# A change to a kernel

A Trainium2 kernel in Tile. Each change is traced through the code before it is run; then its result is given, and at the end why.

## The inputs

From the reference program:

~~~python
kernel_name = 'mk_recurrent_d4_jaxref_r8_984bf0'
~~~

The reference program's inputs, by name, type and shape:

~~~text
L0_attn_x: float32 [1, 2048, 128]
L0_attn_Wq: float32 [128, 128]
L0_attn_bq: float32 [128]
L0_attn_Wk: float32 [128, 128]
L0_attn_bk: float32 [128]
L0_attn_Wv: float32 [128, 128]
L0_attn_bv: float32 [128]
L0_attn_Wo: float32 [128, 128]
L0_attn_bo: float32 [128]
L0_ffn_weight: float32 [128, 128]
L0_ffn_aux_weight1: float32 [128, 128]
L0_ffn_aux_weight2: float32 [128, 128]
L0_ffn_bias: float32 [128]
L1_attn_Wq: float32 [128, 128]
L1_attn_bq: float32 [128]
L1_attn_Wk: float32 [128, 128]
L1_attn_bk: float32 [128]
L1_attn_Wv: float32 [128, 128]
L1_attn_bv: float32 [128]
L1_ffn_router_weight: float32 [32, 128]
L1_ffn_e_score_bias: float32 [32]
L1_ffn_gate_up_proj: float32 [32, 128, 128]
L1_ffn_down_proj: float32 [32, 128, 64]
L1_ffn_shared_gate_w: float32 [128, 128]
L1_ffn_shared_up_w: float32 [128, 128]
L1_ffn_shared_down_w: float32 [128, 128]
L2_attn_W_qkv: float32 [384, 128]
L2_attn_b_qkv: float32 [384]
L2_ffn_Wg: float32 [128, 24]
L2_ffn_W1: float32 [24, 128, 512]
L2_ffn_b1: float32 [24, 512]
L2_ffn_W2: float32 [24, 512, 128]
L2_ffn_b2: float32 [24, 128]
L2_ffn_ln_hid_w: float32 [4, 512]
L2_ffn_ln_hid_b: float32 [4, 512]
L2_ffn_ln_out_w: float32 [128]
L2_ffn_ln_out_b: float32 [128]
L3_attn_qw: float32 [128, 128]
L3_attn_kw: float32 [128, 128]
L3_attn_vw: float32 [128, 128]
L3_attn_ow: float32 [128, 128]
L3_ffn_Wr: float32 [128, 8]
L3_ffn_br: float32 [8]
L3_ffn_W1: float32 [8, 128, 512]
L3_ffn_b1: float32 [8, 512]
L3_ffn_W2: float32 [8, 512, 128]
L3_ffn_b2: float32 [8, 128]
~~~

## The kernel

This version passes the check below. Parts that the changes do not touch are left out, as marked.

~~~python
import math
from contextlib import ExitStack, contextmanager
import concourse.bass as bass
import concourse.tile as tile
from concourse import mybir
from concourse.masks import make_identity
from concourse._compat import with_exitstack
F32 = mybir.dt.float32
FR = mybir.dt.float32r
BF16 = mybir.dt.bfloat16
F16 = mybir.dt.float16
I32 = mybir.dt.int32
# ... lines 13 to 18 left out
P = 128
T = 2048
NT = T // P
CH = 512
NCH = T // CH
TPC = CH // P
NH = 16
HD = 8
VW = HD + 1
# ... lines 28 to 35 stand in the diff
COLS2 = [f"{n}{c}_{f}" for n in "wb" for c in range(4) for f in range(4)]
ROWS = (("L0_attn_bv", P), ("L0_attn_bo", P), ("L0_ffn_bias", P), ("L1_attn_bv", P), ("L1_ffn_e_score_bias", 32),
# ... lines 38 to 40 left out
class Net:
    def __init__(self, ctx, tc, io, out):
        self.tc, self.nc, self.io, self.out = tc, tc.nc, io, out
        self.ctx = ctx
        self.phase, self.phases = None, 0
        nc = self.nc
        pool = lambda name, bufs, **kw: ctx.enter_context(tc.tile_pool(name=name, bufs=bufs, **kw))
# ... lines 48 to 50 left out
        self.dram = pool("dram", 1, space=DRAM)
        self.ps_m = pool("ps_m", 1, space=PSUM)
        self.banks({"s": 4})
        self.x = self.state.tile([P, NT, P], F32, name="x")
# ... lines 55 to 58 left out
    def load_constants(self):
        nc, io = self.nc, self.io
# ... lines 61 to 64 left out
        rows = self.const.tile([P, total], F32, name="rows")
        nc.sync.dma_start(rows, io["rows"].partition_broadcast(P))
        self.row, at = {}, 0
        for n, w in ROWS:
            self.row[n] = rows[:, at : at + w]
            at += w
    @staticmethod
    def zip(*streams):
        at = [[0.0, i, s] for i, s in enumerate(streams)]
        while at:
            now = min(at)
            took = next(now[2], None)
            if took is None:
                at.remove(now)
            else:
                now[0] += took
# ... lines 81 to 85 left out
    def banks(self, tags):
        if self.phase:
            self.phase.close()
        self.phase = ExitStack()
        self.phases += 1
        self.ps_s = self.phase.enter_context(self.tc.tile_pool(name=f"ps_s{self.phases}", bufs=1, space=PSUM))
        self.ps_bufs = tags
    def psum_s(self, name, tag="s"):
        return self.ps_s.tile([P, CH], F32, tag=tag, name=name, bufs=self.ps_bufs[tag])
    def psum_m(self, name, tag="f"):
        if tag in self.ps_bufs:
            return self.psum_s(name, tag)
        return self.ps_m.tile([P, CH], F32, tag=tag, name=name, bufs=2 if tag == "f" else 1)
    def load(self, pool, name, shape, src):
        t = pool.tile(shape, F32, name=name)
        self.nc.sync.dma_start(t, src)
        return t
# ... lines 103 to 115 left out
    def layernorm(self, tag, dst, src, n, eps=1e-5):
# ... lines 117 to 124 left out
        for i in range(n):
            nc.vector.tensor_scalar(dst[:, i, :], src[:, i, :], mv[:, i, 0:1], rs[:, i : i + 1],
# ... lines 127 to 129 left out
    def norm_chunk(self, layer, c, pool, tag="f"):
        nc = self.nc
        xn = pool.tile([P, TPC, P], F32, tag="xn", name=f"xn{layer}_{c}", bufs=2 if layer in (0, 2) else 1)
        xnT = pool.tile([P, CH], F32, tag="xnT", name=f"xnT{layer}_{c}", bufs=2 if layer == 0 else 1)
        self.layernorm(layer, xn, self.xc(c), TPC)
        pt = self.psum_m(f"xnt{layer}_{c}", tag)
        for i in range(TPC):
            nc.tensor.transpose(pt[:, i * P : (i + 1) * P], xn[:, i, :], self.ident)
        nc.scalar.copy(xnT, pt)
        return xn, xnT
    def tokens_matmul(self, name, xnT, w, n=P, tag="f"):
        ps = self.psum_m(name, tag)
        for i in range(TPC):
            self.nc.tensor.matmul(ps[:, i * n : (i + 1) * n], xnT[:, i * P : (i + 1) * P], w, start=True, stop=True)
        return ps[:, : TPC * n].rearrange("p (t f) -> p t f", f=n)
# ... lines 145 to 170 left out
    def gather(self, dst, src, idx):
        self.nc.gpsimd.indirect_dma_start(
            out=dst, out_offset=None, in_=src, in_offset=bass.IndirectOffsetOnAxis(ap=idx, axis=0))
    def tri_mask(self, pool, name, below, above):
        m = pool.tile([P, P], F32, name=name)
        self.nc.gpsimd.memset(m, below)
# ... lines 177 to 183 stand in the diff
        self.hp_p = pool("probs", probs)
# ... lines 185 to 192 stand in the diff
        self.head_sel = hp.tile([P, NH], BF16, name=f"head_sel{layer}")
        self.qd = self.dram.tile([P, 4, T], F32, name=f"qd{layer}")
        self.kd = self.dram.tile([P, 4, T], F32, name=f"kd{layer}")
        self.od = [self.dram.tile([CH, CH], F32, name=f"od{layer}_{c}") for c in range(NCH)]
        fill = self.hp_w.tile([P, 2, CH], F32, tag="ol", name=f"fill{layer}")
        nc.gpsimd.memset(fill[:, 0, :], 0.0)
        sel = self.hp_w.tile([P, NH], F32, tag="sel", name=f"sel{layer}")
        nc.vector.tensor_reduce(sel, self.ident.rearrange("p (h d) -> p h d", d=HD), AX.X, ALU.add)
        nc.vector.tensor_copy(self.head_sel, sel)
        one = self.hp_w.tile([P, 1], F32, tag="one", name=f"one{layer}")
        nc.vector.tensor_reduce(one, self.ident.rearrange("p (h d) -> p h d", d=HD)[:, :, 0:2], AX.XY, ALU.add)
        nc.vector.tensor_scalar(fill[:, 1, :], fill[:, 0, :], one, None, op0=ALU.add)
# ... lines 205 to 212 stand in the diff
    def split(self, hi, lo, src, bias=None):
        nc = self.nc
        if bias is None:
            nc.scalar.copy(hi, src)
            nc.vector.tensor_tensor(lo, src, hi.bitcast(F32), op=ALU.subtract)
# ... lines 218 to 224 stand in the diff
        self.split(pt[:, 0, :], pt[:, 1, :], kq, bias)
        pf = pt.bitcast(F32)
        if k == 0:
            nc.sync.dma_start(self.kd[:, 0:2, cs], pf)
            nc.sync.dma_start(self.kd[:, 2, cs], pf[:, 0, :])
        else:
            nc.sync.dma_start(self.qd[:, 0:2, cs], pf[:, 0:1, :].to_broadcast([P, 2, CH]))
# ... lines 232 to 238 stand in the diff
        nc = self.nc
        dst = self.v4[:, c * TPC : (c + 1) * TPC, :, :HD]
        src = src.rearrange("p t (h d) -> p t h d", d=HD)
        if bias is None:
            nc.vector.tensor_copy(dst, src)
        else:
            nc.vector.tensor_tensor(
                dst, src, bias.rearrange("p (h d) -> p h d", d=HD).unsqueeze(1).to_broadcast([P, TPC, NH, HD]), op=ALU.add)
        nc.vector.tensor_reduce(self.norms[:, 2, c : c + 1], dst, AX.XYZ, ALU.max, apply_absolute_value=True)
    def range_flag(self, scale):
# ... lines 249 to 256 left out
        pb = self.psum_m("rf_ps")
        nc.tensor.transpose(pb[:1, :P], b, self.ident)
        m = sm.tile([1, 1], F32, tag="rf_m", name="rf_m")
        nc.vector.tensor_reduce(m, pb[:1, :P], AX.X, ALU.max)
# ... lines 261 to 278 stand in the diff
    def exact_shift(self, causal, kaug=None):
        nc = self.nc
        shift = self.qd.rearrange("(h d) r n -> d h r n", d=HD)
        with self.tc.tile_pool(name="shifts", bufs=2) as sp:
# ... lines 283 to 291 stand in the diff
                    neg = sp.tile([P, TPC, 4], F32, tag="neg", name=f"neg{g}_{c}")
                    for i in range(TPC):
                        mx = sp.tile([P, 4, NCH], F32, tag="smx", name=f"smx{g}_{c}_{i}")
                        for j in range(4):
# ... lines 296 to 302 stand in the diff
                                nc.vector.tensor_reduce(mx[:, j, kc : kc + 1], s[:, :n], AX.X, ALU.max)
                        nc.vector.tensor_reduce(neg[:, i, :], mx[:, :, :nk], AX.X, ALU.max, negate=True)
                    pt = self.psum_m(f"sxt{g}_{c}")
                    for i in range(TPC):
                        nc.tensor.transpose(pt[:4, i * P : (i + 1) * P], neg[:, i, :], self.ident)
                    hi = sp.tile([4, CH], FR, tag="shi", name=f"shi{g}_{c}")
                    lo = sp.tile([4, CH], FR, tag="slo", name=f"slo{g}_{c}")
# ... lines 310 to 312 left out
    def heads_group(self, c, g, ka, qt, scale, causal, mask=None):
        nc = self.nc
        nk = TPC * (c + 1) if causal else NT
        av = self.psum_m(f"av{self.hname}_{c}_{g}", tag="av")
        def apply_v(kt, o, ps):
            for j in range(4):
                at = (kt * NH + 4 * g + j) * VW
                nc.tensor.matmul(av[32 * j : 32 * j + 32, o:], self.v[:, at : at + 32], ps[j][:, o:],
                                 start=(kt == 0), stop=(kt == nk - 1), skip_group_check=True)
        pending = None
        for kt in range(nk):
# ... lines 324 to 331 stand in the diff
                    nc.vector.copy_predicated(p[:, o : o + P], *mask)
                ps.append(p)
            if pending:
                apply_v(*pending)
            pending = (kt, o, ps)
            yield 2.0 * (CH - o) / CH
        apply_v(*pending)
        ev = self.hp_w.tile([P, CH], F32, tag="ev", name=f"ev{self.hname}_{c}_{g}", bufs=2)
        nc.vector.tensor_copy(ev, av)
        nc.sync.dma_start(self.od[c][P * g : P * (g + 1), :], ev)
        yield 0.5
    def heads_output(self, c):
        nc = self.nc
        ol = self.hp_w.tile([P, 2, CH], F32, tag="ol", name=f"ol{self.hname}_{c}")
        src = self.od[c].rearrange("(h w) n -> h w n", w=32)
        nc.sync.dma_start(ol[:, 0, :], src[:, :HD, :])
        nc.sync.dma_start(ol[:, 1, :], src[:, HD : HD + 1, :].to_broadcast([NH, HD, CH]))
# ... lines 349 to 351 left out
    def open0(self, ctx):
        wp = ctx.enter_context(self.tc.tile_pool(name="w0", bufs=1))
# ... lines 354 to 363 stand in the diff
            for c in range(NCH):
                _, xnT = self.norm_chunk(0, c, tp)
                for k, n in enumerate("kq"):
                    kq = self.psum_s(f"kq0_{c}_{k}")
                    nc.tensor.matmul(kq, w[f"L0_attn_W{n}"], xnT, start=True, stop=True)
                    self.store_part(tp, c, k, kq, self.col[f"L0_attn_b{n}"])
                z = self.tokens_matmul(f"pz{c}", xnT, self.wf0)
                nc.vector.tensor_tensor(self.gate0[c], z, self.row["L0_ffn_bias"].unsqueeze(1).to_broadcast([P, TPC, P]), op=ALU.add)
# ... lines 372 to 378 stand in the diff
        self.q0 = self.next_q(1, 0)
        flag = nc.values_load(flag[0:1, 0:1], min_val=0, max_val=1)
        with self.tc.If(flag):
            self.exact_shift(False, self.kaug0)
            for g in range(4):
                self.zip(self.heads_group(0, g, self.kaug0[g], self.next_q(0, g), SCALE, False))
            self.load_q(self.q0, 1, 0)
            self.qn = self.qbuf.index(self.q0) + 1
    def heads0(self, c, g):
        qt = self.q0 if c == 1 and g == 0 else self.next_q(c, g)
        self.zip(self.heads_group(c, g, self.kaug0[g], qt, SCALE, False))
    def out0(self, c):
        nc, w = self.nc, self.w0
        po = self.tokens_matmul(f"po{c}", self.heads_output(c), w["L0_attn_Wo"], tag="av")
# ... lines 393 to 395 left out
    def ffn0_weight(self, wp, w):
        nc = self.nc
        pf = self.psum_m("pf")
# ... lines 399 to 401 left out
        pf2 = self.psum_m("pf2")
# ... lines 403 to 406 left out
    def open1(self, ctx):
        io = self.io
        sb = ctx.enter_context(self.tc.tile_pool(name="l1", bufs=1, side="right"))
        self.wk1 = ctx.enter_context(self.tc.tile_pool(name="l1w", bufs=2, side="right"))
        self.w1 = (self.load(sb, "wr1", [P, 32], io["L1_ffn_router_weightT"]), self.load(sb, "w1", [P, len(W_L1), P], io["w1"]),
                   *(self.load(sb, n, [P, 17, P], io[f"L1_{n}"]) for n in ("gate", "up", "down")))
        self.kT1 = sb.tile([P, T], F32, name="k1T")
# ... lines 414 to 417 left out
        self.later1 = sb.tile([P, NT], F32, name="later1")
        nc.gpsimd.iota(self.later1, pattern=[[-P, NT]], base=T - P, channel_multiplier=0, allow_small_or_imprecise_dtypes=True)
        self.cap1 = sb.tile([P, NT], F32, name="cap1")
        nc.gpsimd.memset(self.cap1, 0.0)
        nc.gpsimd.memset(self.cap1[:, NT - 1 :], BIG)
    def chunk1(self, c, ft, yt):
        nc, wk, kT, mask = self.nc, self.wk1, self.kT1, self.mask1
        wr, w, wg, wu, wd = self.w1
        E, EP = 32, 16
        _, xnT = self.norm_chunk(1, c, wk, ft)
        comb = self.router1(c, wk, xnT, wr, ft)
        pc = self.psum_m(f"pc1{c}", ft)
# ... lines 430 to 433 left out
        cd = self.dram.tile([EP, 2, CH], F32, tag="cd", name=f"cd{c}", bufs=2)
        nc.sync.dma_start(cd.rearrange("e b n -> (e b) n"), cT)
        qT = wk.tile([P, CH], F32, tag="q1T", name=f"q1T{c}", bufs=1)
        pq = self.psum_m(f"pq1{c}", ft)
        nc.tensor.matmul(pq, w[:, 0, :], xnT, start=True, stop=True)
        nc.scalar.activation(qT, pq, AF.Identity, bias=self.bq1, scale=1.0 / math.sqrt(P))
# ... lines 440 to 445 left out
        py = self.psum_m(f"py1{c}", yt)
# ... lines 447 to 474 left out
    def weight_sums(self, wk, c, qT, ft):
# ... lines 476 to 479 left out
        for k in range(TPC):
            for b in range(nb):
                n = (k + 1) * P if b == c else CH
                s = self.psum_m(f"vs{c}_{k}_{b}", ft)
# ... lines 484 to 487 left out
                nc.scalar.activation(s[:, :n], s[:, :n], AF.Exp, bias=nm[:, k, b : b + 1], accum_out=l[:, k, b : b + 1])
        rows = slice(c * TPC, (c + 1) * TPC)
        top = wk.tile([P, TPC], F32, tag="v_top", name=f"v_top{c}")
        nc.vector.tensor_reduce(top, nm[:, :, :nb], AX.X, ALU.min)
        nc.vector.tensor_tensor(top, top, self.cap1[:, rows], op=ALU.min)
        e = wk.tile([P, TPC, NCH], F32, tag="v_e", name=f"v_e{c}")
# ... lines 494 to 498 left out
        if c == NCH - 1:
            nc.vector.tensor_scalar(top[:, TPC - 1 :], top[:, TPC - 1 :], 0.0, None, op0=ALU.min)
        nc.scalar.activation(top, top, AF.Exp)
        nc.vector.tensor_tensor(top, top, self.later1[:, rows], op=ALU.mult)
# ... lines 503 to 506 left out
    def router1(self, c, wk, xnT, wr, ft):
        nc = self.nc
        E, K = 32, 6
        pl = self.tokens_matmul(f"pl1{c}", xnT, wr, E, ft)
# ... lines 511 to 532 left out
    def open2(self, ctx):
        self.E2, self.C2, self.F2 = 24, 43, 512
        nc, io = self.nc, self.io
        E, C, F = self.E2, self.C2, self.F2
        pool = lambda name: ctx.enter_context(self.tc.tile_pool(name=name, bufs=1, side="left"))
        self.sb2, self.wk2 = sb, wk = pool("l2"), pool("l2w")
        self.wqkv2 = self.load(sb, "wqkv2", [P, 3 * P], io["L2_attn_W_qkvT"])
        self.wg2 = self.load(sb, "wg2", [P, E], io["L2_ffn_Wg"])
        self.bq2 = sb.tile([P, 1], F32, name="bq2")
# ... lines 542 to 548 stand in the diff
            nc.scalar.copy(bp[32 : 32 + E, :], b)
            nc.vector.tensor_tensor(bp[64 : 64 + E, :], b, bp[:E, :].bitcast(F32), op=ALU.subtract)
            self.bp2.append(bp)
# ... lines 552 to 570 left out
        self.k2T = sb.tile([P, T], F32, name="k2T")
        self.v2 = sb.tile([P, NT, P], F32, name="v2")
        self.mask2 = self.tri_mask(sb, "add2", 0.0, -1.0e30)
        self.st2, self.y2 = {}, {}
    def route2(self, c, wk, xnT):
        nc = self.nc
        E, C = self.E2, self.C2
        sb = self.sb2
        lg = self.tokens_matmul(f"pl2{c}", xnT, self.wg2, E)
        gates = wk.tile([P, TPC, E], F32, tag="gates", name=f"gates{c}")
        rest = wk.tile([P, TPC, E], F32, tag="rest", name=f"rest{c}")
        nc.vector.tensor_copy(rest, lg)
# ... lines 583 to 587 left out
        loc = self.psum_m(f"loc{c}")[:, : 2 * TPC * E].rearrange("p (t k e) -> p t k e", k=2, e=E)
# ... lines 589 to 603 left out
        pi = self.psum_m(f"pi{c}")
        oh = wk.tile([P, 2 * TPC, 2, C], F16, tag="oh2", name=f"oh2{c}")
        kt = wk.tile([P, TPC, 2, E], F16, tag="kt2", name=f"kt2{c}")
# ... lines 607 to 610 left out
        nc.vector.tensor_tensor(kt, kept, spread(self.tok2.unsqueeze(2).to_broadcast([P, TPC, 2])), op=ALU.mult)
# ... lines 612 to 614 left out
        inv = wk.tile([2 * C, E // 2], F32, tag="inv2", name=f"inv2{c}")
# ... lines 616 to 638 left out
        pcw = self.psum_m(f"pcw{c}")
        for i in range(TPC):
            nc.tensor.transpose(pcw[:E, i * P : (i + 1) * P], cw[:, i, :], self.ident)
        cwp = wk.tile([96, CH], FR, tag="cwp", name=f"cwp{c}", bufs=2)
        nc.gpsimd.memset(cwp.bitcast(F32), 0.0)
        nc.scalar.copy(cwp[:E, :], pcw[:E, :])
        nc.scalar.copy(cwp[64 : 64 + E, :], pcw[:E, :])
# ... lines 646 to 648 left out
    def first2(self, c):
        nc, wk = self.nc, self.wk2
        E, C, F = self.E2, self.C2, self.F2
        EP, CC = E // 2, 2 * C
        xn, xnT = self.norm_chunk(2, c, wk)
        xd = self.dram.tile([CH, P], F32, tag="xd2", name=f"xd2{c}", bufs=2)
        nc.sync.dma_start(xd.rearrange("(t p) f -> p t f", p=P), xn)
        yield 8
        g, sloti, invi, cwp = yield from self.route2(c, wk, xnT)
        qT = wk.tile([P, CH], F32, tag="q2T", name=f"q2T{c}", bufs=2)
        pq = self.psum_m(f"pq2{c}")
        nc.tensor.matmul(pq, self.wqkv2[:, :P], xnT, start=True, stop=True)
        nc.scalar.activation(qT, pq, AF.Identity, bias=self.bq2, scale=1.0 / math.sqrt(P))
        pk = self.psum_m(f"pk2{c}")
        nc.tensor.matmul(pk, self.wqkv2[:, P : 2 * P], xnT, start=True, stop=True)
        nc.scalar.activation(self.k2T[:, c * CH : (c + 1) * CH], pk, AF.Identity, bias=self.col["L2_bk"])
        nc.vector.tensor_tensor(self.v2[:, c * TPC : (c + 1) * TPC, :],
                                self.tokens_matmul(f"pv2{c}", xnT, self.wqkv2[:, 2 * P :]),
                                self.row["L2_bv"].unsqueeze(1).to_broadcast([P, TPC, P]), op=ALU.add)
        yield 4
        xT = wk.tile([P, EP * CC], F32, tag="xslotT", name=f"xslotT{c}")
        for e0 in range(0, EP, 4):
            px = self.psum_m(f"px{c}_{e0}")
            for e in range(4):
                xs = wk.tile([CC, P], F32, tag="xs", name=f"xs{c}_{e0 + e}", bufs=4)
                self.gather(xs, xd, invi[:CC, e0 + e : e0 + e + 1])
                nc.tensor.transpose(px[:, e * CC : (e + 1) * CC], xs, self.ident[:CC, :CC])
            nc.any.tensor_copy(xT[:, e0 * CC : (e0 + 4) * CC], px[:, : 4 * CC])
            yield 4.5
        hd = self.dram.tile([EP * P, F], F32, name=f"hd{c}")
        for e in range(EP):
            w1 = wk.tile([P, 2, F], F32, tag="w1s", name=f"w1s{c}_{e}", bufs=W1BUFS)
            nc.sync.dma_start(w1, self.io["L2_W1"][:, 2 * e : 2 * e + 2, :])
            ph = self.psum_m(f"ph{c}_{e}")
            for b in range(2):
# ... lines 684 to 690 stand in the diff
        self.st2[c] = xn, qT, hd, g, sloti, invi, cwp
    def second2(self, c):
        nc, wk, io = self.nc, self.wk2, self.io
        E, C, F = self.E2, self.C2, self.F2
        EP, CC = E // 2, 2 * C
        xn, qT, hd, g, sloti, invi, cwp = self.st2[c]
        h2d = self.dram.tile([CH, F], F32, tag="h2d", name=f"h2d{c}", bufs=2)
        for h in range(2):
            ha = wk.tile([P, 2, F], F32, tag="ha", name=f"ha{c}_{h}", bufs=2)
# ... lines 700 to 702 left out
            for k in range(2):
                i = 2 * h + k
                hb = wk.tile([P, F], F32, tag="hb", name=f"hb{c}_{i}", bufs=2)
                self.gather(ha[:, k, :], hd, sloti[:, i, 0:1])
                self.gather(hb, hd, sloti[:, i, 1:2])
                pb = self.psum_m(f"pb{c}_{i}", "g")
# ... lines 709 to 720 left out
        yd = self.dram.tile([EP * P, P], F32, tag="yd", name=f"yd{c}", bufs=2)
        for e0 in range(0, EP, 4):
            py = self.psum_m(f"py2{c}_{e0}", "y")
# ... lines 724 to 730 stand in the diff
                for f in range(TPC):
                    nc.tensor.transpose(pg[:, f * CC : (f + 1) * CC], hg[:, f * P : (f + 1) * P], self.ident[:CC, :CC])
                for f in range(TPC):
                    nc.scalar.activation(hT[:, f, :], pg[:, f * CC : (f + 1) * CC], AF.Relu,
                                         scale=self.col[f"w{c}_{f}"], bias=self.col[f"b{c}_{f}"])
                for f in range(TPC):
                    for b in range(2):
                        at = b * (CC - 64)
                        nc.tensor.matmul(py[64 * b : 64 * b + 64, (e - e0) * P : (e - e0 + 1) * P],
                                         hT[:, f, at : at + 64], w2[:, b, f, :],
                                         start=(f == 0), stop=(f == TPC - 1), skip_group_check=True)
                yield 1.2
# ... lines 743 to 749 stand in the diff
        nc.vector.tensor_tensor(y.rearrange("p t f -> p (t f)"), pb, xn.rearrange("p t f -> p (t f)"), op=ALU.add)
        yield 4
        for i in range(TPC):
            ya = wk.tile([P, P], F32, tag="ya", name=f"ya{c}_{i}", bufs=2)
            yb = wk.tile([P, P], F32, tag="yb", name=f"yb{c}_{i}", bufs=2)
            self.gather(ya, yd, sloti[:, i, 0:1])
            self.gather(yb, yd, sloti[:, i, 1:2])
# ... lines 757 to 762 left out
        self.y2[c] = y
        yield 8
    def attend2(self, c):
        nc, wk = self.nc, self.wk2
# ... lines 767 to 769 left out
        for k in range(TPC):
            mx = wk.tile([P, NCH], F32, tag="w_mx", name=f"w_mx{c}_{k}", bufs=2)
            lp = wk.tile([P, NCH], F32, tag="w_lp", name=f"w_lp{c}_{k}", bufs=2)
            blocks = []
            for b in range(nb):
                n = (k + 1) * P if b == c else CH
                s = self.psum_s(f"ws{c}_{k}_{b}", "a")
# ... lines 777 to 781 left out
                blocks.append((sc, n))
            top = wk.tile([P, 1], F32, tag="w_top", name=f"w_top{c}_{k}", bufs=2)
            nc.vector.tensor_reduce(top, mx[:, :nb], AX.X, ALU.max, negate=True)
            po = self.psum_m(f"w_o{c}_{k}", "av")
            for b, (sc, n) in enumerate(blocks):
                nc.scalar.activation(sc[:, :n], sc[:, :n], AF.Exp, bias=top, accum_out=lp[:, b : b + 1])
                pt = self.psum_s(f"w_pt{c}_{k}_{b}", "a")
# ... lines 789 to 800 left out
    def open3(self, ctx):
        nc, io = self.nc, self.io
        pool = lambda name: ctx.enter_context(self.tc.tile_pool(name=name, bufs=1, side="right"))
        self.sb3, self.wk3 = sb, wk = pool("l3"), pool("l3w")
        self.wqkv3 = self.load(sb, "wqkv3", [P, 3 * P], io["L3_attn_qkvw"])
        self.wo3 = self.load(sb, "wo3", [P, P], io["L3_attn_ow"])
        self.wr3 = self.load(sb, "wr3", [P, 8], io["L3_ffn_Wr"])
        self.cos3 = self.load(sb, "cos", [P, NT, 4], io["rope_cos"])
        self.sin3 = self.load(sb, "sin", [P, NT, 4], io["rope_sin"])
        later = sb.tile([P, P], I32, name="later3")
        nc.gpsimd.memset(later, 1)
        nc.gpsimd.affine_select(out=later, in_=later, pattern=[[-1, P]], compare_op=ALU.is_gt,
                                fill=0, base=0, channel_multiplier=1)
# ... lines 814 to 821 stand in the diff
        iota = dict(base=0, channel_multiplier=0, allow_small_or_imprecise_dtypes=True)
        self.tri3 = sb.tile([P, P], F32, name="tri3")
        nc.gpsimd.memset(self.tri3, 1.0)
        nc.gpsimd.affine_select(out=self.tri3, in_=self.tri3, pattern=[[1, P]], compare_op=ALU.is_gt,
                                fill=0.0, base=0, channel_multiplier=-1)
        self.ones3 = sb.tile([P, P], F32, name="ones3")
        nc.gpsimd.memset(self.ones3, 1.0)
        self.iota3 = sb.tile([P, P], F32, name="iota3")
        nc.gpsimd.iota(self.iota3, pattern=[[1, P]], **iota)
# ... lines 831 to 850 stand in the diff
            x1, x2 = pairs(x)[:, :, :, :, 0], pairs(x)[:, :, :, :, 1]
            r1, r2 = pairs(rot)[:, :, :, :, 0], pairs(rot)[:, :, :, :, 1]
            nc.vector.tensor_tensor(a1, x1, cb, op=ALU.mult)
            nc.vector.tensor_tensor(a2, x2, sn, op=ALU.mult)
            nc.vector.tensor_tensor(r1, a1, a2, op=ALU.subtract)
# ... lines 856 to 876 stand in the diff
        oh = self.oh3[:, c0 * TPC : c1 * TPC, :]
# ... lines 878 to 884 stand in the diff
        cnt = wk.tile([P, n + 1, E], F32, tag="cnt3", name=f"cnt3{name}", bufs=2)
# ... lines 886 to 909 left out
        nc.vector.tensor_scalar(begin, begin, float(P), None, op0=ALU.mult)
# ... lines 911 to 924 left out
        ge = wk.tile([1, ns, E], F32, tag="ge3", name=f"ge3{name}")
        nc.vector.tensor_tensor(ge, iota_s[:1].unsqueeze(2).to_broadcast([1, ns, E]),
                                end[:1].unsqueeze(1).to_broadcast([1, ns, E]), op=ALU.is_ge)
        es = wk.tile([1, ns], F32, tag="es3", name=f"es3{name}")
# ... lines 929 to 935 stand in the diff
            nc.vector.tensor_scalar(rh, self.iota3, row[:, t : t + 1], None, op0=ALU.is_equal)
            nc.vector.tensor_scalar(tv, iota_s, tf[:, t : t + 1], self.tok3[:, t : t + 1], op0=ALU.is_equal, op1=ALU.mult)
            nc.tensor.matmul(pi[:, :ns], rh, tv, start=(t == 0), stop=(t == n - 1))
        inv = sb.tile([P, ns], U32, name=f"inv3{name}")
        nc.vector.tensor_copy(inv, pi[:, :ns])
# ... lines 941 to 971 stand in the diff
        nc.vector.tensor_tensor(ys, py[:, :P], w[:, 2 * F + TPC :], op=ALU.add)
# ... lines 973 to 983 stand in the diff
            self.gather(y[:, t, :], yd, slu[:, t : t + 1])
        nc.vector.tensor_tensor(y, y, self.gate3[:, c * TPC : (c + 1) * TPC].unsqueeze(2).to_broadcast([P, TPC, P]), op=ALU.mult)
        po = self.tokens_matmul(f"po3{c}", self.heads_output(c), self.wo3, tag="av")
        self.gated_add(wk, c, po, y)
    def general3(self):
        nc = self.nc
        flag = nc.values_load(self.range_flag(SCALE)[0:1, 0:1], min_val=0, max_val=1)
        with self.tc.If(flag):
            self.exact_shift(True)
            for c in range(NCH):
                nc.sync.dma_start(self.xc(c), self.x3d[c * CH : (c + 1) * CH, :].rearrange("(t p) f -> p t f", p=P))
                self.zip(self.heads3(c))
                self.out3(c)
    def run(self, layers=(0, 1, 2, 3)):
        nc = self.nc
        xv = self.io["x"].rearrange("(t p) c -> p t c", p=P)
        for c in range(NCH):
            nc.sync.dma_start(self.xc(c), xv[:, c * TPC : (c + 1) * TPC, :])
        self.load_constants()
        ctx = [ExitStack() for _ in range(4)]
        low = lambda: self.later(LATER)
        if 0 in layers:
            self.open0(ctx[0])
            self.start0()
        if 1 in layers:
            with low():
                self.open1(ctx[1])
        def chunk1(c, *tags):
            if 1 in layers:
                with self.later(0):
                    self.chunk1(c, *tags)
        if 0 in layers:
            for c in range(1, NCH):
# ... lines 1017 to 1021 left out
            self.out0(NCH - 1)
        else:
            chunk1(0, "f", "y")
        ctx[0].close()
        self.banks({"g": 2, "a": 2})
        if 0 not in layers:
# ... lines 1028 to 1061 stand in the diff
        ov = self.out.rearrange("(t p) c -> p t c", p=P)
        for c in range(NCH):
            nc.sync.dma_start(ov[:, c * TPC : (c + 1) * TPC, :], self.xc(c))
@with_exitstack
def tile_net(ctx: ExitStack, tc: tile.TileContext, io, out, layers=(0, 1, 2, 3)):
    Net(ctx, tc, io, out).run(layers)
def host_layout(inputs):
    import numpy as np
    a = {k: np.asarray(v) for k, v in inputs.items()}
    a["L0_ffn_weightT"] = a["L0_ffn_weight"].T
    a["L0_ffn_aux_weight1T"] = a["L0_ffn_aux_weight1"].T
    a["L2_bq"], a["L2_bk"], a["L2_bv"] = np.split(a["L2_attn_b_qkv"], 3)
    io = {"x": a["L0_attn_x"].reshape(T, P)}
# ... lines 1075 to 1079 left out
    io["rows"] = np.concatenate([a[n] for n, _ in ROWS])
    io["w0"] = np.stack([a[n] for n in W_L0], axis=1)
    io["w1"] = np.stack([a[n] for n in W_L1], axis=1)
    io["L1_ffn_router_weightT"] = a["L1_ffn_router_weight"].T
# ... lines 1084 to 1089 left out
    io["L1_down"] = np.concatenate([down, a["L1_ffn_shared_down_w"].T[None]]).transpose(1, 0, 2)
    io["L2_attn_W_qkvT"] = a["L2_attn_W_qkv"].T
    for n in ("Wg", "b1", "b2"):
        io[f"L2_ffn_{n}"] = a[f"L2_ffn_{n}"]
# ... lines 1094 to 1097 left out
    inv_freq = 1.0 / 10000.0 ** (np.arange(0, HD, 2, dtype=np.float32) / np.float32(HD))
    freq = np.arange(T, dtype=np.float32)[:, None] * inv_freq.astype(np.float32)[None, :]
    for n, f in (("cos", np.cos), ("sin", np.sin)):
        io[f"rope_{n}"] = f(freq).astype(np.float32).reshape(NT, P, 4).transpose(1, 0, 2)
# ... lines 1102 to 1107 left out
def kernel(**inputs):
# ... lines 1109 to 1112 left out
    io = {k: nc.dram_tensor(f"in_{k}", v.shape, mybir.dt.from_np(v.dtype), kind="ExternalInput").ap()
          for k, v in arrays.items()}
    out = nc.dram_tensor("out_0", (T, P), F32, kind="ExternalOutput").ap()
# ... lines 1116 to 1118 left out
    return r.results[0]["out_0"].reshape(1, T, P)
~~~

## The check

Each version is built for the chip and then run in the instruction-level simulator with its race detector on. The run must end, and the outputs must be finite and agree with the reference within bounds. A version can fail by a data race, a semaphore race, a deadlock, NaN or inf, wrong values, a read of memory that it has not written, or a refusal by the build. The simulator fills memory that was never written with NaN and refuses most reads of bytes that still belong to an earlier tile. Tile gives a tile its slot at its first write; tiles of one tag take their slots in the order in which the code first writes them, while other ready work may be reordered; a deadlock over slots is found when the kernel is built. The race detector takes semaphore waits and drains, with what follows from them, as order. Queue order serves between TensorE's matmuls and transposes, except in the row-tile case below; on another engine it does not order a compute instruction's write after an earlier compute instruction's read, whatever the distance. It also counts as data races, when nothing orders them, two engines on one PSUM bank and 32-partition quadrant, reads included; two matmuls from different row tiles of one tiling mode into one bank and quadrant; and two Pool instructions in which different Q7 cores both read or both write the same 16 partitions, the cores being counted from each operand's start partition. A wait on an engine's compute instruction covers its earlier compute instructions. Most reads of SBUF or PSUM bytes last written under another tensor's name are refused, padding included.

## Change 1, to the kernel above

~~~diff
--- before.py
+++ after.py
@@ -28,8 +28,10 @@
 SCALE = HD ** -0.5
 EXP_RANGE = 70.0
 LATER = 10**6
-W1BUFS = 3
-PROBS3 = 10
+W1BUFS = 2
+PROBS3 = 8
+KBUFS3 = 5
+NHEADS3 = 2
 V_RANGE = 1.0e4
 BIG = 3.0e38
 COLS = ("L0_attn_bq", "L0_attn_bk", "L1_attn_bq", "L1_attn_bk", "L2_bq", "L2_bk")
@@ -177,7 +179,7 @@
         self.nc.gpsimd.affine_select(out=m, in_=m, pattern=[[-1, P]], compare_op=ALU.is_ge,
                                      fill=above, base=0, channel_multiplier=1)
         return m
-    def heads_init(self, ctx, layer, side, kbufs, probs):
+    def heads_init(self, ctx, layer, side, kbufs, probs, qbufs=2):
         nc, tc = self.nc, self.tc
         pool = lambda name, bufs: ctx.enter_context(tc.tile_pool(name=f"{name}{layer}", bufs=bufs, side=side))
         self.hp = hp = pool("heads", 1)
@@ -185,8 +187,9 @@
         self.hp_w = pool("hwork", 1)
         self.hname = layer
         self.kbufs = kbufs
-        self.qbuf = [hp.tile([P, 4, CH], FR, name=f"qt{layer}_{i}") for i in range(2)]
-        self.qn = 0
+        self.qbuf, self.qn = [], 0
+        for _ in range(qbufs):
+            self.add_q(hp)
         self.v = hp.tile([P, NT * NH * VW + 32], F32, name=f"v{layer}")
         self.v4 = self.v[:, : NT * NH * VW].rearrange("p (t h w) -> p t h w", h=NH, w=VW)
         self.norms = hp.tile([P, 3, NCH], F32, name=f"norms{layer}")
@@ -205,8 +208,6 @@
         for k, d in enumerate((self.kd, self.qd)):
             nc.sync.dma_start(d[:, 3, :].rearrange("p (c n) -> p c n", n=CH),
                               fill[:, 1 - k, :].unsqueeze(1).to_broadcast([P, NCH, CH]))
-        for q in self.qbuf:
-            nc.gpsimd.memset(q.bitcast(F32), 0.0)
         nc.gpsimd.memset(self.v4[:, :, :, HD:], 1.0)
         nc.gpsimd.memset(self.v[:, NT * NH * VW :], 0.0)
         nc.gpsimd.memset(self.norms, 0.0)
@@ -218,7 +219,7 @@
         else:
             nc.scalar.activation(hi, src, AF.Identity, bias=bias)
             nc.vector.scalar_tensor_tensor(lo, src, bias, hi.bitcast(F32), op0=ALU.add, op1=ALU.subtract)
-    def store_part(self, tp, c, k, kq, bias=None):
+    def store_part(self, tp, c, k, kq, bias=None, tag="f"):
         nc = self.nc
         cs = slice(c * CH, (c + 1) * CH)
         pt = tp.tile([P, 2, CH], FR, tag="parts", name=f"parts{self.hname}_{c}_{k}")
@@ -232,7 +233,7 @@
             nc.sync.dma_start(self.qd[:, 2, cs], pf[:, 1, :])
         sq = tp.tile([P, CH], BF16, tag="sq", name=f"sq{self.hname}_{c}_{k}")
         nc.gpsimd.tensor_tensor(sq, pf[:, 0, :], pf[:, 0, :], op=ALU.mult)
-        pn = self.psum_m(f"pnorm{self.hname}_{c}_{k}")
+        pn = self.psum_m(f"pnorm{self.hname}_{c}_{k}", tag)
         nc.tensor.matmul(pn[:NH, :], self.head_sel, sq, start=True, stop=True)
         nc.vector.tensor_reduce(self.norms[:NH, k, c : c + 1], pn[:NH], AX.X, ALU.max)
     def store_v(self, c, src, bias=None):
@@ -261,18 +262,22 @@
         flag = sm.tile([1, 1], I32, tag="rf_flag", name="rf_flag")
         nc.vector.tensor_scalar(flag, m, 1.0, None, op0=ALU.is_gt)
         return flag
-    def k_tile(self, name):
-        return self.hp.tile([P, T], FR, tag="kaug", name=f"kaug{self.hname}_{name}", bufs=self.kbufs)
-    def load_k(self, dst, g, c0, c1):
+    def load_k(self, name, g, c):
+        k = self.hp.tile([P, CH], FR, tag="kaug", name=f"kaug{self.hname}_{name}_{g}_{c}", bufs=self.kbufs)
         rows = self.kd.rearrange("p r n -> (p r) n")
-        self.nc.sync.dma_start(dst[:, c0 * CH : c1 * CH].bitcast(F32), rows[P * g : P * (g + 1), c0 * CH : c1 * CH])
+        self.nc.sync.dma_start(k.bitcast(F32), rows[P * g : P * (g + 1), c * CH : (c + 1) * CH])
+        return k
+    def add_q(self, pool):
+        q = pool.tile([P, 4, CH], FR, name=f"qt{self.hname}_{len(self.qbuf)}")
+        self.nc.gpsimd.memset(q.bitcast(F32), 0.0)
+        self.qbuf.append(q)
     def load_q(self, dst, c, g):
         rows = self.qd.rearrange("p r n -> (p r) n")
         for j in range(4):
             self.nc.sync.dma_start(dst[32 * j : 32 * j + 32, j, :].bitcast(F32),
                                    rows[P * g + 32 * j : P * g + 32 * j + 32, c * CH : (c + 1) * CH])
     def next_q(self, c, g):
-        q = self.qbuf[self.qn % 2]
+        q = self.qbuf[self.qn % len(self.qbuf)]
         self.qn += 1
         self.load_q(q, c, g)
         return q
@@ -283,9 +288,7 @@
             if causal:
                 mask = self.tri_mask(sp, "xs_mask", 0.0, -1.0e30)
             for g in range(4):
-                ka = kaug[g] if kaug else self.k_tile(f"x{g}")
-                if not kaug:
-                    self.load_k(ka, g, 0, NCH)
+                ka = kaug[g] if kaug else [self.load_k("x", g, c) for c in range(NCH)]
                 for c in range(NCH):
                     qt = self.next_q(c, g)
                     nk = c + 1 if causal else NCH
@@ -296,7 +299,7 @@
                             for kc in range(nk):
                                 n = (i + 1) * P if causal and kc == c else CH
                                 s = self.psum_m(f"sx{g}_{c}_{i}_{j}_{kc}")
-                                nc.tensor.matmul(s, qt[:, j, i * P : (i + 1) * P], ka[:, kc * CH : (kc + 1) * CH],
+                                nc.tensor.matmul(s, qt[:, j, i * P : (i + 1) * P], ka[kc],
                                                  start=True, stop=True)
                                 if causal and kc == c:
                                     nc.vector.tensor_tensor(s[:, n - P : n], s[:, n - P : n], mask, op=ALU.add)
@@ -324,8 +327,8 @@
             o = max(0, kt * P - c * CH) if causal else 0
             ps = []
             for j in range(4):
-                s = self.psum_s(f"s{self.hname}_{c}_{g}_{kt}_{j}")
-                nc.tensor.matmul(s[:, o:], ka[:, kt * P : (kt + 1) * P], qt[:, j, o:], start=True, stop=True)
+                s = self.psum_s(f"s{self.hname}_{c}_{g}_{kt}_{j}", "s" if "s" in self.ps_bufs else "a")
+                nc.tensor.matmul(s[:, o:], ka[kt // TPC][:, kt % TPC * P : (kt % TPC + 1) * P], qt[:, j, o:], start=True, stop=True)
                 p = self.hp_p.tile([P, CH], F32, tag="p", name=f"p{self.hname}_{c}_{g}_{kt}_{j}")
                 nc.scalar.activation(p[:, o:], s[:, o:], AF.Exp, scale=scale)
                 if causal and kt * P >= c * CH:
@@ -354,10 +357,10 @@
         self.wp0 = wp
         wt = self.load(wp, "w0", [P, len(W_L0), P], self.io["w0"])
         self.w0 = {n: wt[:, i, :] for i, n in enumerate(W_L0)}
-        self.heads_init(ctx, 0, None, 4, 10)
+        self.heads_init(ctx, 0, None, 4 * NCH, 10)
     def start0(self):
         nc, w = self.nc, self.w0
-        self.kaug0 = [self.k_tile(g) for g in range(4)]
+        self.kaug0 = [[] for _ in range(4)]
         self.gate0 = [self.wp0.tile([P, TPC, P], F32, name=f"gate0_{c}") for c in range(NCH)]
         self.wf0 = self.ffn0_weight(self.wp0, w)
         with self.tc.tile_pool(name="parts0", bufs=2) as tp:
@@ -372,7 +375,7 @@
                 nc.scalar.activation(self.gate0[c], self.gate0[c], AF.Tanh)
                 self.store_v(c, self.tokens_matmul(f"pv{c}", xnT, w["L0_attn_Wv"]), self.row["L0_attn_bv"])
                 for g in range(4):
-                    self.load_k(self.kaug0[g], g, c, c + 1)
+                    self.kaug0[g].append(self.load_k("", g, c))
         flag = self.range_flag(SCALE)
         for g in range(4):
             self.zip(self.heads_group(0, g, self.kaug0[g], self.next_q(0, g), SCALE, False))
@@ -542,7 +545,8 @@
         nc.vector.tensor_scalar(self.bq2, self.col["L2_bq"], 1.0 / math.sqrt(P), None, op0=ALU.mult)
         self.bp2 = []
         for n, w in (("b1", F), ("b2", P)):
-            b = self.load(wk, f"{n}_raw", [E, w], io[f"L2_ffn_{n}"])
+            b = wk.tile([P, F], F32, tag="hs", name=f"{n}_raw", bufs=2)[:E, :w]
+            nc.sync.dma_start(b, io[f"L2_ffn_{n}"])
             bp = sb.tile([96, w], FR, name=f"{n}p")
             nc.gpsimd.memset(bp.bitcast(F32), 0.0)
             nc.scalar.copy(bp[:E, :], b)
@@ -684,7 +688,7 @@
                 at = e * CC + b * (CC - 64)
                 nc.tensor.matmul(ph[64 * b : 64 * b + 64, :], xT[:, at : at + 64], w1[:, b, :],
                                  start=True, stop=True, skip_group_check=True)
-            hs = wk.tile([P, F], F32, tag="hs", name=f"hs{c}_{e}", bufs=3)
+            hs = wk.tile([P, F], F32, tag="hs", name=f"hs{c}_{e}", bufs=2)
             nc.any.tensor_copy(hs, ph)
             nc.sync.dma_start(hd[e * P : (e + 1) * P, :], hs)
             yield 1
@@ -724,7 +728,7 @@
             for e in range(e0, e0 + 4):
                 w2 = wk.tile([P, 2, TPC, P], F32, tag="w2s", name=f"w2s{c}_{e}", bufs=2)
                 nc.sync.dma_start(w2, io["L2_W2"][:, 2 * e : 2 * e + 2, :, :])
-                hg = wk.tile([CC, F], F32, tag="hg", name=f"hg{c}_{e}", bufs=3)
+                hg = wk.tile([CC, F], F32, tag="hg", name=f"hg{c}_{e}", bufs=2)
                 self.gather(hg, h2d, invi[:CC, e : e + 1])
                 pg = self.psum_m(f"pg{c}_{e}", "g")
                 hT = wk.tile([P, TPC, CC], F32, tag="hT", name=f"hT{c}_{e}", bufs=2)
@@ -743,7 +747,7 @@
             ys = wk.tile([P, 4, P], F32, tag="ys", name=f"ys{c}_{e0}")
             nc.any.tensor_copy(ys.rearrange("p a f -> p (a f)"), py)
             nc.sync.dma_start(yd[e0 * P : (e0 + 4) * P, :].rearrange("(e p) f -> p e f", p=P), ys)
-        y = wk.tile([P, TPC, P], F32, tag="y2", name=f"y2{c}", bufs=2)
+        y = wk.tile([P, TPC, P], F32, tag="y2", name=f"y2{c}", bufs=1)
         pb = self.psum_m(f"pb2{c}", "g")
         for i in range(TPC):
             nc.tensor.matmul(pb[:, i * P : (i + 1) * P], cwp[:, i * P : (i + 1) * P], self.bp2[1], start=True, stop=True)
@@ -814,8 +818,8 @@
         zero = sb.tile([P, P], F32, name="zero3")
         nc.gpsimd.memset(zero, 0.0)
         self.mask3 = (later, zero)
-        self.heads_init(ctx, 3, "right", 2, PROBS3)
-        self.xd3 = [self.dram.tile([2 * CH, P], F32, name=f"xd3_{k}") for k in range(2)]
+        self.heads_init(ctx, 3, "right", KBUFS3, PROBS3, 1)
+        self.xd3 = self.dram.tile([T, P], F32, name="xd3")
         self.x3d = self.dram.tile([T, P], F32, name="x3d")
         self.gate3 = sb.tile([P, NT], F32, name="gate3")
         self.oh3 = sb.tile([P, NT, 8], F32, name="oh3")
@@ -831,20 +835,23 @@
         self.tok3 = sb.tile([P, NT], F32, name="tok3")
         nc.gpsimd.iota(self.tok3, pattern=[[P, NT]], base=0, channel_multiplier=1, allow_small_or_imprecise_dtypes=True)
         self.y3 = {}
-    def prepare3(self, c):
+    def close3(self, ctx):
+        self.wk3b = ctx.enter_context(self.tc.tile_pool(name="l3b", bufs=1, side="left"))
+        self.add_q(self.wk3b)
+    def prepare3(self, c, tag):
         nc, wk = self.nc, self.wk3
         x3 = self.x3d[c * CH : (c + 1) * CH, :].rearrange("(t p) f -> p t f", p=P)
         nc.sync.dma_start(x3, self.xc(c))
-        xn, xnT = self.norm_chunk(3, c, wk)
-        nc.sync.dma_start(self.xd3[c // 2][c % 2 * CH : (c % 2 + 1) * CH, :].rearrange("(t p) f -> p t f", p=P), xn)
+        xn, xnT = self.norm_chunk(3, c, wk, tag)
+        nc.sync.dma_start(self.xd3[c * CH : (c + 1) * CH, :].rearrange("(t p) f -> p t f", p=P), xn)
         shape = [P, TPC, 16, 4]
         cb = self.cos3[:, c * TPC : (c + 1) * TPC, :].unsqueeze(2).to_broadcast(shape)
         sn = self.sin3[:, c * TPC : (c + 1) * TPC, :].unsqueeze(2).to_broadcast(shape)
         for k in (0, 1):
             w = self.wqkv3[:, (1 - k) * P : (2 - k) * P]
-            x = wk.tile([P, TPC, P], F32, tag="qk3", name=f"qk3{c}_{k}", bufs=2)
-            nc.scalar.copy(x, self.tokens_matmul(f"pq3{c}_{k}", xnT, w))
-            rot = wk.tile([P, TPC, P], F32, tag="rot3", name=f"rot3{c}_{k}", bufs=2)
+            x = wk.tile([P, TPC, P], F32, tag="qk3", name=f"qk3{c}_{k}")
+            nc.scalar.copy(x, self.tokens_matmul(f"pq3{c}_{k}", xnT, w, tag=tag))
+            rot = wk.tile([P, TPC, P], F32, tag="rot3", name=f"rot3{c}_{k}")
             a1 = wk.tile([P, TPC, 16, 4], F32, tag="t31", name=f"t31{c}_{k}")
             a2 = wk.tile([P, TPC, 16, 4], F32, tag="t32", name=f"t32{c}_{k}")
             pairs = lambda t: t.rearrange("p t (h d b) -> p t h d b", d=4, b=2)
@@ -856,21 +863,21 @@
             nc.vector.tensor_tensor(a1, x1, sn, op=ALU.mult)
             nc.vector.tensor_tensor(a2, x2, cb, op=ALU.mult)
             nc.vector.tensor_tensor(r2, a1, a2, op=ALU.add)
-            kq = self.psum_m(f"kq3{c}_{k}")
+            kq = self.psum_m(f"kq3{c}_{k}", tag)
             for i in range(TPC):
                 nc.tensor.transpose(kq[:, i * P : (i + 1) * P], rot[:, i, :], self.ident)
-            self.store_part(wk, c, k, kq)
-        self.store_v(c, self.tokens_matmul(f"pv3{c}", xnT, self.wqkv3[:, 2 * P :]))
+            self.store_part(wk, c, k, kq, tag=tag)
+        self.store_v(c, self.tokens_matmul(f"pv3{c}", xnT, self.wqkv3[:, 2 * P :], tag=tag))
         E = 8
         lg = wk.tile([P, TPC, E], F32, tag="lg3", name=f"lg3{c}")
-        nc.vector.tensor_tensor(lg, self.tokens_matmul(f"pl3{c}", xnT, self.wr3, E),
+        nc.vector.tensor_tensor(lg, self.tokens_matmul(f"pl3{c}", xnT, self.wr3, E, tag),
                                 self.row["L3_ffn_br"].unsqueeze(1).to_broadcast([P, TPC, E]), op=ALU.add)
         probs = wk.tile([P, TPC, E], F32, tag="probs3", name=f"probs3{c}")
         self.softmax_rows(wk, probs, lg, E, "r3_")
         nc.vector.tensor_reduce(self.gate3[:, c * TPC : (c + 1) * TPC], probs, AX.X, ALU.max)
         self.first_max(wk, self.oh3[:, c * TPC : (c + 1) * TPC, :], probs, E, "fm3", c)
     def sort3(self, c0, c1):
-        nc, wk, sb = self.nc, self.wk3, self.sb3
+        nc, wk, sb = self.nc, self.wk3b, self.wk3b
         E = 8
         n = TPC * (c1 - c0)
         ns = n + E - 1
@@ -878,7 +885,7 @@
         name = f"_{c0}"
         iota_s = self.iota3[:, :ns]
         ohf = oh.rearrange("p t e -> p (t e)")
-        pr = self.psum_s(f"pr3{name}")
+        pr = self.psum_m(f"pr3{name}")
         pr0, pr1 = (pr[:, k * n * E : (k + 1) * n * E].rearrange("p (t e) -> p t e", e=E) for k in range(2))
         nc.tensor.matmul(pr[:, : n * E], self.tri3, ohf, start=True, stop=True)
         nc.tensor.matmul(pr[:, n * E : 2 * n * E], self.ones3, ohf, start=True, stop=True)
@@ -929,7 +936,7 @@
         nc.vector.tensor_reduce(es, ge, AX.X, ALU.add)
         esi = sb.tile([1, ns], I32, name=f"esi3{name}")
         nc.vector.tensor_scalar(esi, es, float(E - 1), None, op0=ALU.min)
-        pi = self.psum_s(f"pi3{name}")
+        pi = self.psum_m(f"pi3{name}", "y")
         for t in range(n):
             rh = wk.tile([P, P], F16, tag="rh3", name=f"rh3{name}_{t}", bufs=2)
             tv = wk.tile([P, ns], F16, tag="tv3", name=f"tv3{name}_{t}", bufs=2)
@@ -941,31 +948,31 @@
         yd = self.dram.tile([ns * P, P], F32, name=f"yd3{name}")
         for c in range(c0, c1):
             self.y3[c] = yd, slu[:, (c - c0) * TPC : (c - c0 + 1) * TPC]
-        self.tiles3 = [(name, s, esi, inv, self.xd3[c0 // 2], yd) for s in range(ns)]
+        self.tiles3 = [(name, s, esi, inv, self.xd3, yd) for s in range(ns)]
     def ffn3(self, took):
         for a in self.tiles3:
             self.slots3(*a)
             yield took / len(self.tiles3)
     def slots3(self, name, s, esi, inv, xd, yd):
-        nc, wk, io = self.nc, self.wk3, self.io
+        nc, wk, io = self.nc, self.wk3b, self.io
         E, F = 8, 512
         e = nc.values_load(esi[0:1, s : s + 1], engines=[mybir.EngineType.Pool], min_val=0, max_val=E - 1)
         w = wk.tile([P, 2 * F + TPC + P], F32, tag="w3", name=f"w3{name}_{s}", bufs=2)
         nc.gpsimd.dma_start(w, io["L3_W"][bass.ds(e, 1)].rearrange("e p f -> (e p) f"))
         xs = wk.tile([P, P], F32, tag="xs3", name=f"xs3{name}_{s}", bufs=2)
         self.gather(xs, xd, inv[:, s : s + 1])
-        px = self.psum_s(f"px3{name}_{s}")
+        px = self.psum_m(f"px3{name}_{s}")
         nc.tensor.transpose(px[:, :P], xs, self.ident)
         xT = wk.tile([P, P], F32, tag="xT3", name=f"xT3{name}_{s}", bufs=2)
         nc.vector.tensor_copy(xT, px[:, :P])
-        ph = self.psum_s(f"ph3{name}_{s}")
+        ph = self.psum_m(f"ph3{name}_{s}")
         for f in range(TPC):
             nc.tensor.matmul(ph[:, f * P : (f + 1) * P], w[:, f * P : (f + 1) * P], xT, start=True, stop=True)
         h = wk.tile([P, TPC, P], F32, tag="h3", name=f"h3{name}_{s}", bufs=2)
         for f in range(TPC):
             nc.vector.tensor_scalar(h[:, f, :], ph[:, f * P : (f + 1) * P], w[:, 2 * F + f : 2 * F + f + 1], 0.0,
                                     op0=ALU.add, op1=ALU.max)
-        py = self.psum_s(f"py3{name}_{s}")
+        py = self.psum_m(f"py3{name}_{s}")
         for f in range(TPC):
             nc.tensor.matmul(py[:, :P], h[:, f, :], w[:, F + f * P : F + (f + 1) * P], start=(f == 0), stop=(f == TPC - 1))
         ys = wk.tile([P, P], F32, tag="ys3", name=f"ys3{name}_{s}", bufs=2)
@@ -973,11 +980,10 @@
         nc.sync.dma_start(yd[s * P : (s + 1) * P, :], ys)
     def heads3(self, c):
         for g in range(4):
-            ka = self.k_tile(f"{c}_{g}")
-            self.load_k(ka, g, 0, c + 1)
+            ka = [self.load_k(c, g, b) for b in range(c + 1)]
             yield from self.heads_group(c, g, ka, self.next_q(c, g), SCALE, True, self.mask3)
     def out3(self, c):
-        nc, wk = self.nc, self.wk3
+        nc, wk = self.nc, self.wk3b
         y = wk.tile([P, TPC, P], F32, tag="y3", name=f"y3{c}", bufs=2)
         yd, slu = self.y3[c]
         for t in range(TPC):
@@ -1028,34 +1034,37 @@
             chunk1(1, "a", "av")
             chunk1(2, "a", "av")
         chunk1(3, "a", "av")
+        ctx[1].close()
         if 2 in layers:
             self.open2(ctx[2])
+        if 3 in layers:
+            self.open3(ctx[3])
+        if 2 in layers:
             for _ in self.first2(0):
                 pass
-            for c in range(NCH):
+        heads = 0
+        for c in range(NCH):
+            if 2 in layers:
                 self.zip(self.second2(c), *[self.first2(c + 1)] * (c + 1 < NCH))
                 with low():
                     s = self.attend2(c)
                 self.gated_add(self.wk2, c, s, self.y2[c])
-        ctx[1].close()
+            if 3 in layers and c < NCH - 1:
+                with low():
+                    self.prepare3(c, "a")
+                    if c < NHEADS3:
+                        self.zip(self.heads3(c))
         ctx[2].close()
         self.banks({"s": 4})
         if 3 in layers:
-            self.open3(ctx[3])
-            self.prepare3(0)
-            self.prepare3(1)
-            self.zip(self.heads3(0))
-            self.sort3(0, 2)
-            self.prepare3(2)
-            self.zip(self.heads3(1), self.ffn3(60))
-            self.out3(0)
-            self.out3(1)
-            self.prepare3(3)
-            self.zip(self.heads3(2))
-            self.sort3(2, 4)
-            self.zip(self.heads3(3), self.ffn3(60))
-            self.out3(2)
-            self.out3(3)
+            self.close3(ctx[3])
+            self.prepare3(NCH - 1, "f")
+            for c in range(NHEADS3, NCH - 1):
+                self.zip(self.heads3(c))
+            self.sort3(0, NCH)
+            self.zip(self.heads3(NCH - 1), self.ffn3(60))
+            for c in range(NCH):
+                self.out3(c)
             self.general3()
             ctx[3].close()
         self.phase.close()
~~~

### Trace

1. The diff, hunk by hunk.
- Constants: `W1BUFS` 3→2, `PROBS3` 10→8, new `KBUFS3 = 5`, `NHEADS3 = 2`.
- `heads_init`: `qbufs` argument; `add_q` now makes and zeroes the q tiles.
- `store_part`: PSUM tag passed in.
- `load_k`: one `[P, CH]` tile of tag `kaug` per chunk; `next_q` cycles over `len(self.qbuf)`.
- `exact_shift`, `heads_group`: `ka` is a list; score tag `"s"` or `"a"`.
- `open0`/`start0`: 16 `kaug` slots of `[P, CH]`.
- `open2`: raw biases use tag `hs`, `bufs=2`.
- `hs` 3→2, `hg` 3→2, `y2` 2→1.
- `open3`: one q buffer; `xd3` is a single `[T, P]` tile.
- `close3`: left pool `l3b`, second q buffer.
- `prepare3`: tag argument; `qk3`, `rot3` single-buffered.
- `sort3`, `slots3`, `out3`: pool `wk3b`; PSUM moves to tags `f` and `y`.
- `run`: `ctx[1]` closes earlier, layer 3 opens during layer 2, one `sort3(0, NCH)`.

2. PSUM count. `ps_m` is opened on the outer context. Tag `f` has 2 banks, `av` has 1, and any other tag not in `ps_bufs` gets 1. `second2` calls `self.psum_m(f"py2{c}_{e0}", "y")` under `{"g": 2, "a": 2}`, so `y` already lives in `ps_m`: f 2 + av 1 + y 1 = 4 banks. Each phase pool adds 4 (`s` 4, or `g` 2 + `a` 2). The total is 8 of the 8 banks that the Trainium skill's "PSUM — Partial Sum Buffer" gives. The new uses (`a`, `f`, `y`) add no tag.

3. Widths in `sort3(0, 4)`: n = 16, ns = 23, n·E = 128. `pr[:, n * E : 2 * n * E]` ends at column 256 of 512. `pi[:, :ns]` is 23 columns and `iota_s` is 23 ≤ 128. Both fit.

4. Token ids in the sort. `tv` is `F16` and takes `self.tok3[:, t : t + 1]`, whose values are t·128 + p. Before, t ran 0..7, ids 0..1023, indexing a half tile. Now t runs 0..15, ids 0..2047, indexing the whole `xd3`. Does fp16 hold them? Its 11-bit significand makes integers up to 2048 exact, so 2047 survives. `rh` is a 0/1 comparison of fp32 operands. The matmul sums one nonzero term per slot into fp32. Empty slots give id 0, a written row. The slot arithmetic (lines 886 to 924) is left out.

5. Who writes `xd3` before the gathers? `prepare3(c)` writes rows c·512..(c+1)·512 for c = 0, 1, 2 in the loop and c = 3 after `close3`. `sort3` follows all four, so `self.gather(xs, xd, ...)` finds all 2048 rows written under the name `xd3`. `oh3` and `gate3` are likewise complete for 16 tiles.

6. `kaug` slots, layer 3, 5 slots. `heads3(3)`, g = 0, loads 4 tiles; g = 1 loads one more at once, and its other three wait for g = 0's matmuls, which need only earlier tiles. `exact_shift(True)` holds 4 tiles per g over all c: 4 ≤ 5, and g+1's second load waits for g's last matmul on `ka[0]`, which does not depend on it. No slot cycle. Layer 0 keeps 16 tiles in 16 slots. Index check: kt = 15 gives `ka[3][:, 384:512]`; for causal c = 1, nk = 8 and kt = 7 gives `ka[1]`, the last of c + 1 = 2 entries. `ka[kc]` is `[P, 512]`, filling `s`.

7. Order of data between layers. `prepare3(c)` follows `self.gated_add(self.wk2, c, s, self.y2[c])`, so it reads the finished chunk c. `first2(c + 1)` reads only chunk c+1 of `x`, and `attend2` uses `k2T`/`v2`. `heads3(c)` reads `kd` chunks 0..c, `qd` chunk c and `v` tiles kt < 4(c+1), all from `prepare3(0..c)` and `heads_init`. The 32-wide `v` window at kt = 3, head 15, starts at 63·9 = 567 and ends at 599, past tile 3's end at 576. It reads tile 4's columns, which `prepare3(1)` has not yet written when `heads3(0)` is traced. Is that a new unwritten read? In the old order `heads3(0)` followed `prepare3(1)`, `heads3(1)` followed `prepare3(2)`, and `heads3(2)` followed `prepare3(3)`. Each head group had the next chunk's `v` written first, and the last had the pad `self.v[:, NT * NH * VW :]` zeroed. The new order removes that lead.

8. The overrun followed through. `heads_init` writes only `self.v4[:, :, :, HD:]` (value 1.0) and the tail pad. `store_v` writes `self.v4[:, c * TPC : (c + 1) * TPC, :, :HD]`. In `heads3(0)`, g = 3, kt = 3, `at = (48 + 12 + j) * 9` is 540, 549, 558, 567, with ends 572, 581, 590, 599. For j = 1, columns 576..580 are tile 4, head 0, d = 0..4, written only by `store_v(1)`. That call is traced after `heads3(0)`, inside `prepare3(1)`, so Tile makes it wait for this read rather than the reverse. The matmul `self.v[:, at : at + 32]` thus reads bytes never written under `v3`, on every schedule. `heads3(1)` repeats this at kt = 7 into tile 8.

9. What those bytes hold. Pool `heads3` is on `side="right"`, opened after `ctx[1].close()`, which frees the right-side pools `l1` and `l1w`. `l1` holds `wr1`, `w1`, three `[P, 17, P]` weights (3·8704 = 26112 bytes), `k1T` (8192 bytes) and more. Ahead of `v3` on that side come `l3` and `l3w`, and `v3` itself is 2336·4 = 9344 bytes. It likely overlaps bytes last written by layer 1 tiles, or by layer 0 tiles where it reaches further in. Such a read is refused. Were the bytes fresh, they would feed only `av` rows 32j+9 and up (for j = 1, 32j+27 and up), above the rows `heads_output` reads (`src[:, :HD, :]` and row `HD`). Either case is a read of memory not written under its name.

10. Remaining places.
- One q buffer during the loop: `add_q` zeroes it, and `load_q` waits for the previous group's matmuls. After `close3`, qn = 8 and the index alternates 0, 1, with the new tile zeroed first.
- Tag `a`, 2 banks, four scores per kt: each is freed by its `Exp`, which needs a `p` slot. At most 4 pending + 4 new = 8 = `PROBS3`, and the pending four are released by `apply_v` after the new four scores. It is tight but closes.
- Tag `av`: `heads3(c)` and `attend2(c + 1)` take it in code order, each finishing on earlier data.
- `y2` with one slot: `gated_add(c)` reads it before `second2(c + 1)` writes.
- `hs` raw biases: `[:E, :w]` is loaded and only that is read; two tiles, two slots, released before `hs0_0`.
- `slots3` on `f`: `px` is copied out before `py` needs its bank.
- Pool closing: left `l2`, `l2w` close before `l3b` opens; the right-side pools stay.
- SBUF now holds layers 2 and 3 together. Many tile sizes are in left-out lines, so the total cannot be formed.

11. Weighing. A build refusal for SBUF space would come first but is only possible; the printed lines cannot show it. No slot cycle was found. The read of `v3` columns 576..598 in `heads3(0)`, g = 3, kt = 3, precedes `store_v(1)` on every schedule. The forecast is a failure by reading memory not yet written under that tile's name.

Verdict before the run: it reads memory that it has not written, or goes out of bounds (chance of passing: 9 in 100).

### Result

The version read memory that it had not written, or went out of bounds.

~~~text
RuntimeError: Attempt to read data for sbuf tensor v3_12178 (id: 1753) accessed memory that's potentially conflicting with
  - v_l3_12005 (line 482, id: 1723)
~~~

## Trying a fix

Steps 7 to 9 found it: the refused tile `v3_12178` is the `v` of layer 3, over bytes of `v_l3_12005`, likely a layer 1 tile. Every column a 32-wide window reaches needs a write under `v3`; zeroing `self.v` in `heads_init` also covers `heads3(1)`.

~~~diff
--- before.py
+++ after.py
@@ -209,6 +209,6 @@
             nc.sync.dma_start(d[:, 3, :].rearrange("p (c n) -> p c n", n=CH),
                               fill[:, 1 - k, :].unsqueeze(1).to_broadcast([P, NCH, CH]))
+        nc.gpsimd.memset(self.v, 0.0)
         nc.gpsimd.memset(self.v4[:, :, :, HD:], 1.0)
-        nc.gpsimd.memset(self.v[:, NT * NH * VW :], 0.0)
         nc.gpsimd.memset(self.norms, 0.0)
     def split(self, hi, lo, src, bias=None):
~~~

All 2336 columns of `v` are written before any `store_v` or window read, and the ones follow the zeros in code order, so Tile keeps the values. The overrun now gives finite, unused rows of `av`. No tile or slot is added, and the build already passed once. The remaining risk is a second fault later in layer 3, in the merged sort or the reused slots, partly in left-out lines. Chance of passing: 84 in 100.

The patched version passed the check.

The run bears out that `v` lacked writes under its own name, and it completes layer 3, the merged sort included (not run on a chip). The patch removes the unwritten read and keeps the whole change. It widens a memset: each `store_v` now follows a zeroing of 2336 columns on Pool. By the code, zeroing columns 576 to 598 and 1152 to 1174 would also do, if it came ahead of the memset of ones as well as of `store_v`: columns 584, 593, 1160 and 1169 must end as 1.0. That was not run.

## Why change 1 failed

For most operands, here the matmul's `self.v[:, at : at + 32]`, the check asks that every column read be written under its own tile's name, whether or not the result is used. Before the change `prepare3(c + 1)` ran ahead of `heads3(c)` for c = 0, 1 and 2, layer 0 stored every chunk first, and the zeroed tail pad served the last chunk.

By the code only the checker objects: stale columns feed output rows 9 and up of a head's 32, and `heads_output` loads rows 0 to 8 (chip not run).

The trace in hindsight. Steps 7 and 8 decided it and hold: the 32-wide window against the end of the chunk, and the lost lead of `prepare3(c + 1)`. Step 7's "The new order removes that lead" applies to `heads3(0)` and `heads3(1)` alone: `heads3(2)` still follows `prepare3(3)`. Step 9's overlap with layer 1 tiles was a guess on pool placement, which the message supports: its line 482 is line 479 before the change, in the left-out part of layer 1's `weight_sums`. Step 9's list of what lies ahead of `v3` leaves out the q tile, which `heads_init` makes before `v` in the same pool. Step 4 and step 7's remark on `attend2` rested on left-out lines. The SBUF doubt of steps 10 and 11 is settled, since the version built and ran. The patched version keeps the slot counts and the token ids up to 2047, so they hold in the simulator. No second fault showed.

To carry over. When a change moves a consumer earlier relative to the writes of a shared tile, compute the last column of any operand window wider than the data it needs, and check that those extra columns are already written under that tile's name at the new point.
